# A change to a kernel

A Trainium2 kernel in Tile. Each change is traced through the code before it is run; then its result is given, and at the end why.

## The kernel

This version passes the check below. Lines that stand in the diff are not repeated here, as marked.

~~~python
import numpy as np
from contextlib import ExitStack
import concourse.bass as bass
import concourse.tile as tile
import concourse.bacc as _bacc
from concourse import mybir
from concourse.bass_utils import run_bass_kernel_spmd
from concourse.masks import make_identity
from concourse._compat import with_exitstack
F32 = mybir.dt.float32
BF16 = mybir.dt.bfloat16
I32 = mybir.dt.int32
AF = mybir.ActivationFunctionType
ALU = mybir.AluOpType
PSUM = bass.MemoryType.PSUM
DRAM = bass.MemoryType.DRAM
P = 128
T = 512
DM = 256
DI = 512
NS = 64
# ... lines 22 to 60 stand in the diff
    def w4(name):
        return wk.tile([P, 2, T], F32, tag="w4", name=name, bufs=3)
    def w2(name):
        return wk.tile([P, T], F32, tag="w2", name=name, bufs=4)
    def w1(name):
        return wk.tile([P, T], BF16, tag="w1", name=name, bufs=3)
    def small(name, n):
        return wk.tile([P, n], F32, tag="sm%d" % n, name=name, bufs=4)
    ident = cp.tile([P, P], F32, tag="ident", name="ident")
    make_identity(nc, ident)
    eps = cp.tile([P, 1], F32, tag="eps", name="eps")
    nc.vector.memset(eps, EPS)
    ring = cp.tile([P, NSLOT, 8, T], F32, tag="ring", name="ring")
    win = cp.tile([P, 2, 2 * DI], F32, tag="win", name="win")
    nc.sync.dma_start(win, W_in.rearrange("(k p) n -> p k n", p=P))
    wx = cp.tile([P, 4, 16], F32, tag="wx", name="wx")
    wxp = cp.tile([P, 4, 32], F32, tag="wxp", name="wxp")
    wbc = cp.tile([P, 4, 128], F32, tag="wbc", name="wbc")
    wxv = W_xproj.rearrange("(k p) n -> p k n", p=P)
    nc.sync.dma_start(wx, wxv[:, :, 0:16])
    nc.sync.dma_start(wbc, wxv[:, :, 16:144])
    nc.vector.memset(wxp, 0.0)
    nc.vector.tensor_copy(wxp[:, :, 0:16], wx)
    wdt = cp.tile([P, DI], F32, tag="wdt", name="wdt")
    nc.vector.memset(wdt, 0.0)
    for k in range(4):
        nc.sync.dma_start(wdt[32 * k : 32 * k + 16, :], W_dt)
    wout = cp.tile([P, 4, DM], F32, tag="wout", name="wout")
    nc.sync.dma_start(wout, W_out.rearrange("(k p) n -> p k n", p=P))
    cw = cp.tile([P, 4, 4], F32, tag="cw", name="cw")
    nc.sync.dma_start(cw, conv_w.rearrange("(k p) o t -> p k (o t)", p=P))
    cb = cp.tile([P, 4], F32, tag="cb", name="cb")
    nc.sync.dma_start(cb, conv_b.rearrange("(k p) -> p k", p=P))
    bdt = cp.tile([P, 4], F32, tag="bdt", name="bdt")
    nc.sync.dma_start(bdt, b_dt.rearrange("(k p) -> p k", p=P))
    dd = cp.tile([P, 4], F32, tag="dd", name="dd")
    nc.sync.dma_start(dd, Dp.rearrange("(k p) -> p k", p=P))
    lnw = cp.tile([P, 2], F32, tag="lnw", name="lnw")
    nc.sync.dma_start(lnw, ln_w.rearrange("(k p) -> p k", p=P))
    lnb = cp.tile([P, 2], F32, tag="lnb", name="lnb")
    nc.sync.dma_start(lnb, ln_b.rearrange("(k p) -> p k", p=P))
    selb = cp.tile([96, 16, P], BF16, tag="selb", name="selb")
    sv = sel.rearrange("k p m -> k (p m)")
    for h in range(4):
        st = w2("selst%d" % h)
        nc.sync.dma_start(st[0:96, :], sv[:, h * T : (h + 1) * T])
# ... lines 107 to 114 stand in the diff
    nc.sync.dma_start(
        al.rearrange("p (k n) -> p k n", k=4), A_log.rearrange("(k p) n -> p k n", p=P)
    )
    al2 = w2("al2")[:, 0:256]
    al2v = al2.rearrange("p (j d n) -> p j d n", d=2, j=2)
    nc.vector.tensor_copy(al2v, alv)
    pa = dense_ps("pa")
    for j in range(2):
        nc.tensor.transpose(pa[:, j * P : (j + 1) * P], al2[:, j * P : (j + 1) * P], ident)
    a2f = a2.rearrange("p j n -> p (j n)")
    nc.scalar.activation(a2f, pa[:, 0:256], AF.Exp)
    nc.vector.tensor_scalar(a2f, a2f, -1.0, None, ALU.mult)
    wgu = cp.tile([P, 2, 2 * HID], F32, tag="wgu", name="wgu")
    wd = cp.tile([P, 6, DM], F32, tag="wd", name="wd")
    for m, src in enumerate((w_gate, w_up)):
        for k in range(6):
            ti = wk.tile([P, DM], I32, tag="w2", name="wi%d_%d" % (m, k), bufs=4)
            nc.sync.dma_start(ti, src[k * P : (k + 1) * P, :])
            tf = w2("wf%d_%d" % (m, k))[:, 0:DM]
            nc.vector.tensor_scalar(tf, ti, 1.0 / 127.0, None, ALU.mult)
            pw = dense_ps("pw%d_%d" % (m, k))
            for c in range(2):
                nc.tensor.transpose(
                    pw[:, c * P : (c + 1) * P], tf[:, c * P : (c + 1) * P], ident
                )
            nc.scalar.copy(
                wgu[:, :, m * HID + k * P : m * HID + (k + 1) * P],
                pw[:, 0:256].rearrange("p (c m) -> p c m", c=2),
            )
    for c in range(2):
        for k3 in range(3):
            ti = wk.tile([P, DM], I32, tag="w2", name="wdi%d_%d" % (c, k3), bufs=4)
            nc.sync.dma_start(
                ti, w_down[c * P : (c + 1) * P, k3 * DM : (k3 + 1) * DM]
            )
            tf = w2("wdf%d_%d" % (c, k3))[:, 0:DM]
            nc.vector.tensor_scalar(tf, ti, 1.0 / 127.0, None, ALU.mult)
            pw = dense_ps("pwd%d_%d" % (c, k3))
            for j in range(2):
                nc.tensor.transpose(
                    pw[:, j * P : (j + 1) * P], tf[:, j * P : (j + 1) * P], ident
                )
            nc.scalar.copy(
                wd[:, k3 * 2 : k3 * 2 + 2, c * P : (c + 1) * P],
                pw[:, 0:256].rearrange("p (j m) -> p j m", j=2),
            )
    cz = cp.tile([P, 64, 32], F32, tag="cz", name="cz")
    nc.vector.memset(cz.rearrange("p a b -> p (a b)"), 0.0)
    carry = cp.tile([P, 256], F32, tag="carry", name="carry")
    ctail = cp.tile([P, 4, 3], F32, tag="ctail", name="ctail")
    def layer_stats(src, name):
        mv = wk.tile([P, 4, 2], F32, tag="mv", name="mv" + name, bufs=2)
        for s in range(4):
# ... lines 168 to 409 stand in the diff
        x1 = as_tok(w4("x1" + nm_))
        nc.sync.dma_start(x1, F["rsum"])
        for h in range(2):
            po = dense_ps("po%s_%d" % (nm_, h))
            for s2 in range(2):
                s = h * 2 + s2
                for k in range(4):
                    nc.tensor.matmul(
                        po[:, s2 * DM : (s2 + 1) * DM],
                        y2[:, k, s * P : (s + 1) * P],
                        wout[:, k, :],
# ... lines 421 to 526 stand in the diff
    L0_ffn_w_gate, L0_ffn_w_up, L0_ffn_w_down,
):
    arrays = [
        L0_attn_x, L0_attn_ln_w, L0_attn_ln_b, L0_attn_W_in, L0_attn_conv_w, L0_attn_conv_b,
        L0_attn_W_xproj, L0_attn_W_dt, L0_attn_b_dt, L0_attn_A_log, L0_attn_D, L0_attn_W_out,
        L0_ffn_w_gate, L0_ffn_w_up, L0_ffn_w_down,
    ]
    arrays = [np.ascontiguousarray(a) for a in arrays] + list(layout_constants())
    nc = _bacc.Bacc("TRN2", target_bir_lowering=False, num_devices=1)
    aps = []
    ins = {}
    for i, a in enumerate(arrays):
        name = "in%d" % i
        aps.append(
            nc.dram_tensor(name, a.shape, mybir.dt.from_np(a.dtype), kind="ExternalInput").ap()
        )
        ins[name] = a
    o = nc.dram_tensor("out", L0_attn_x.shape, F32, kind="ExternalOutput").ap()
    with tile.TileContext(nc) as tc:
        mamba_ffn_kernel(tc, *aps, o)
    r = run_bass_kernel_spmd(nc, [ins], core_ids=[0])
    return r.results[0]["out"]
~~~

## The check

Each version is built for the chip and then run in the instruction-level simulator with its race detector on. The run must end, and the outputs must be finite and agree with the reference within bounds. A version can fail by a data race, a semaphore race, a deadlock, NaN or inf, wrong values, a read of memory that it has not written, or a refusal by the build. The simulator fills memory that was never written with NaN and refuses most reads of bytes that still belong to an earlier tile. Tile gives a tile its slot at its first write; tiles of one tag take their slots in the order in which the code first writes them, while other ready work may be reordered; a deadlock over slots is found when the kernel is built.

## Change 1, to the kernel above

~~~diff
--- before.py
+++ after.py
@@ -22,39 +22,47 @@
 HID = 768
 EPS = 1e-5
 NSLOT = 6
-DVE_SHARE = 1
+DVE_PAIRS = 3
+LA = 3
 def layout_constants():
     sel = np.zeros((96, 16, 128), np.float32)
     for s in range(3):
         for d in range(2):
             for p in range(16):
                 sel[s * 32 + d * 16 + p, p, d * 64 : (d + 1) * 64] = 1.0
-    ext = np.zeros((128, 8, 128), np.float32)
+    ext = np.zeros((128, 8, 32), np.float32)
+    perm = np.zeros((128, 128), np.float32)
     for cg in range(4):
         for i in range(2):
             for t in range(8):
                 for d in range(2):
-                    k = cg * 32 + i * 16 + 2 * t + d
-                    ext[k, t, d * 64 + (cg * 2 + i) * 8 + t] = 1.0
-    return sel, ext
+                    c = (t % 2) * 16 + d * 8 + cg * 2 + i
+                    ext[cg * 32 + i * 16 + 2 * t + d, t, c] = 1.0
+                    perm[(t // 2) * 32 + c, d * 64 + (cg * 2 + i) * 8 + t] = 1.0
+    return sel, ext, perm
 @with_exitstack
 def mamba_ffn_kernel(
     ctx: ExitStack,
     tc: tile.TileContext,
     x, ln_w, ln_b, W_in, conv_w, conv_b, W_xproj, W_dt, b_dt, A_log, Dp, W_out,
-    w_gate, w_up, w_down, sel, ext, out,
+    w_gate, w_up, w_down, sel, ext, perm, out,
 ):
     nc = tc.nc
     B, L, _ = x.shape
     NQ = L // T
     cp = ctx.enter_context(tc.tile_pool(name="cp", bufs=1))
     wk = ctx.enter_context(tc.tile_pool(name="wk", bufs=1))
-    pd = ctx.enter_context(tc.tile_pool(name="pd", bufs=2, space=PSUM))
-    pe = ctx.enter_context(tc.tile_pool(name="pe", bufs=3, space=PSUM))
+    pd = ctx.enter_context(tc.tile_pool(name="pd", bufs=1, space=PSUM))
+    pe = ctx.enter_context(tc.tile_pool(name="pe", bufs=4, space=PSUM))
     pc = ctx.enter_context(tc.tile_pool(name="pc", bufs=2, space=PSUM))
     px = ctx.enter_context(tc.tile_pool(name="px", bufs=1, space=PSUM))
     dr = ctx.enter_context(tc.tile_pool(name="dr", bufs=2, space=DRAM))
+    hold = [None]
+    cur = [None]
+    def done():
+        hold[0] = None
     def dense_ps(name):
+        hold[0] = cur[0]
         return pd.tile([P, T], F32, tag="dense", name=name)
     def w8(name):
         return wk.tile([P, 4, T], F32, tag="w8", name=name, bufs=2)
@@ -107,8 +115,10 @@
         nc.vector.tensor_copy(
             selb.rearrange("k p m -> k (p m)")[:, h * T : (h + 1) * T], st[0:96, :]
         )
-    exs = cp.tile([P, 8, P], F32, tag="exs", name="exs")
+    exs = cp.tile([P, 8, 32], F32, tag="exs", name="exs")
     nc.sync.dma_start(exs, ext)
+    prm = cp.tile([P, P], F32, tag="prm", name="prm")
+    nc.sync.dma_start(prm, perm)
     a2 = cp.tile([P, 2, P], F32, tag="a2", name="a2")
     al = w2("al")[:, 0:256]
     alv = al.rearrange("p (d j n) -> p j d n", d=2, j=2)
@@ -168,242 +178,217 @@
             st = wk.tile([P, 6], F32, tag="bst", name="st%s%d" % (name, s), bufs=4)
             nc.vector.bn_stats(st, src[:, s, :])
             nc.vector.bn_aggr(mv[:, s, :], st)
+        return mv
+    def layer_scale(mv, name):
+        ve = small("ve" + name, 4)
+        nc.vector.tensor_scalar(ve, mv[:, :, 1], EPS, None, ALU.add)
         rs = small("rs" + name, 4)
-        nc.scalar.activation(rs, mv[:, :, 1], AF.Ln, bias=eps)
+        nc.scalar.activation(rs, ve, AF.Ln)
         nc.scalar.activation(rs, rs, AF.Exp, scale=-0.5)
+        yield
+        t = small("nt" + name, 4)
+        nc.vector.tensor_tensor(t, rs, rs, ALU.mult)
+        nc.vector.scalar_tensor_tensor(t, t, -0.5, ve, ALU.mult, ALU.mult)
+        nc.vector.scalar_tensor_tensor(rs, t, 1.5, rs, ALU.add, ALU.mult)
         nm = small("nm" + name, 4)
         nc.vector.scalar_tensor_tensor(nm, mv[:, :, 0], -1.0, rs, ALU.mult, ALU.mult)
         return rs, nm
     def as_tok(t):
         return t.rearrange("p a t -> p (a t)").rearrange("p (s c) -> p s c", s=4)
-    def front(b, q, res):
-        nm_ = "%d_%d" % (b, q)
+    def normalise(dst, src, sc):
+        rs, nm = sc
+        for s in range(4):
+            nc.scalar.activation(
+                dst[:, s, :], src[:, s, :], AF.Identity, bias=nm[:, s : s + 1], scale=rs[:, s : s + 1]
+            )
+            if s == 1:
+                yield
+    def to_channels(src, c, name):
+        pt = dense_ps("pt%s_%d" % (name, c))
+        for s in range(4):
+            nc.tensor.transpose(pt[:, s * P : (s + 1) * P], src[:, s, c * P : (c + 1) * P], ident)
+        return pt
+    def front(F):
+        nm_, b, q = F["nm"], F["b"], F["q"]
         xt = as_tok(w4("x" + nm_))
         tok = x[b, q * T : (q + 1) * T, :].rearrange("(s p) c -> p s c", p=P)
         nc.sync.dma_start(xt, tok)
         yield
-        rs, nm = layer_stats(xt, "a" + nm_)
+        yield
+        yield
+        mv = layer_stats(xt, "a" + nm_)
+        sc = yield from layer_scale(mv, "a" + nm_)
         xn = as_tok(w4("xn" + nm_))
-        for s in range(4):
-            nc.scalar.activation(
-                xn[:, s, :], xt[:, s, :], AF.Identity, bias=nm[:, s : s + 1], scale=rs[:, s : s + 1]
-            )
-        yield
-        rs2, nm2 = layer_stats(xn, "b" + nm_)
+        yield
+        yield from normalise(xn, xt, sc)
+        yield
+        mv = layer_stats(xn, "b" + nm_)
+        sc = yield from layer_scale(mv, "b" + nm_)
         nc.vector.tensor_tensor(xt, xt, xn, ALU.add)
         rsum = dr.tile([P, 4, DM], F32, tag="rsum", name="rsum" + nm_)
         nc.sync.dma_start(rsum, xt)
-        for s in range(4):
-            nc.scalar.activation(
-                xn[:, s, :], xn[:, s, :], AF.Identity, bias=nm2[:, s : s + 1], scale=rs2[:, s : s + 1]
-            )
+        yield
+        yield from normalise(xn, xn, sc)
         yield
         xnT = w4("xnT" + nm_)
         for c in range(2):
-            pt = dense_ps("pt%s_%d" % (nm_, c))
-            for s in range(4):
-                nc.tensor.transpose(
-                    pt[:, s * P : (s + 1) * P], xn[:, s, c * P : (c + 1) * P], ident
-                )
+            pt = to_channels(xn, c, "f" + nm_)
+            yield
             nc.scalar.activation(
                 xnT[:, c, :], pt, AF.Identity, bias=lnb[:, c : c + 1], scale=lnw[:, c : c + 1]
             )
-        yield
+            done()
+            yield
+        def inproj(o, k):
+            pi = dense_ps("pi%s_%d" % (nm_, o // P + k))
+            for c in range(2):
+                nc.tensor.matmul(
+                    pi, win[:, c, o + k * P : o + (k + 1) * P], xnT[:, c, :],
+                    start=(c == 0), stop=(c == 1),
+                )
+            return pi
         u = w8("u" + nm_)
         for k in range(4):
-            pi = dense_ps("pi%s_%d" % (nm_, k))
-            for c in range(2):
-                nc.tensor.matmul(
-                    pi, win[:, c, k * P : (k + 1) * P], xnT[:, c, :], start=(c == 0), stop=(c == 1)
-                )
+            pi = inproj(0, k)
             xi = wk.tile([P, T + 3], F32, tag="xi", name="xi%s_%d" % (nm_, k), bufs=1)
             if q == 0:
                 nc.vector.memset(xi[:, 0:3], 0.0)
             else:
                 nc.vector.tensor_copy(xi[:, 0:3], ctail[:, k, :])
+            yield
+            yield
             nc.scalar.copy(xi[:, 3 : T + 3], pi)
             nc.scalar.activation(
                 u[:, k, :], pi, AF.Identity, bias=cb[:, k : k + 1], scale=cw[:, k, 3:4]
             )
+            done()
+            yield
             for j in range(3):
                 nc.vector.scalar_tensor_tensor(
                     u[:, k, :], xi[:, j : j + T], cw[:, k, j : j + 1], u[:, k, :], ALU.mult, ALU.add
                 )
             nc.vector.tensor_copy(ctail[:, k, :], xi[:, T : T + 3])
-            yield
-        for k in range(4):
-            nc.scalar.activation(u[:, k, :], u[:, k, :], AF.Silu)
+        szs = []
+        for h in range(2):
+            sz = w4("sz%s_%d" % (nm_, h))
+            szs.append(sz)
+            for k2 in range(2):
+                pz = inproj(DI, h * 2 + k2)
+                yield
+                yield
+                nc.scalar.copy(sz[:, k2, :], pz)
+                done()
+        nc.scalar.activation(u, u, AF.Silu)
+        for h in range(2):
+            nc.scalar.activation(szs[h], szs[h], AF.Silu)
         yield
         szd = dr.tile([P, 4, T], F32, tag="szd", name="szd" + nm_)
         qd = dr.tile([P, 4, T], F32, tag="qd", name="qd" + nm_)
-        for k in range(4):
-            pz = dense_ps("pz%s_%d" % (nm_, k))
-            for c in range(2):
-                nc.tensor.matmul(
-                    pz, win[:, c, DI + k * P : DI + (k + 1) * P], xnT[:, c, :],
-                    start=(c == 0), stop=(c == 1),
-                )
-            sz = w2("sz%s_%d" % (nm_, k))
-            nc.scalar.activation(sz, pz, AF.Silu)
-            nc.sync.dma_start(szd[:, k, :], sz)
-            qq = w2("qq%s_%d" % (nm_, k))
-            nc.vector.scalar_tensor_tensor(
-                qq, u[:, k, :], dd[:, k : k + 1], sz, ALU.mult, ALU.mult
-            )
-            nc.sync.dma_start(qd[:, k, :], qq)
-        yield
         pb = dense_ps("pb" + nm_)
         for k in range(4):
             nc.tensor.matmul(pb, wbc[:, k, :], u[:, k, :], start=(k == 0), stop=(k == 3))
+            if k == 1:
+                yield
         b2 = wk.tile([P, T], F32, tag="b2", name="b2" + nm_, bufs=2)
         c2 = wk.tile([P, T], F32, tag="c2", name="c2" + nm_, bufs=1)
+        yield
+        yield
         nc.scalar.copy(b2[0:64, :], pb[0:64, :])
         nc.scalar.copy(c2[64:128, :], pb[64:128, :])
+        done()
         nc.sync.dma_start(b2[64:128, :], b2[0:64, :])
         nc.sync.dma_start(c2[0:64, :], c2[64:128, :])
+        yield
         pdt = dense_ps("pdt" + nm_)
         for k in range(4):
             nc.tensor.matmul(
                 pdt[32 * k : 32 * k + 32, :], wxp[:, k, :], u[:, k, :], start=True, stop=True
             )
+        yield
         dtr = w2("dtr" + nm_)
         nc.scalar.copy(dtr, pdt)
+        done()
         yield
         dusc = dr.tile([DI, T], F32, tag="dusc", name="dusc" + nm_)
         dsc = dr.tile([3, DI, T], BF16, tag="dsc", name="dsc" + nm_)
         for k in range(4):
             pv = dense_ps("pv%s_%d" % (nm_, k))
             nc.tensor.matmul(pv, wdt[:, k * P : (k + 1) * P], dtr, start=True, stop=True)
+            yield
             e = w2("e%s_%d" % (nm_, k))
             nc.scalar.activation(e, pv, AF.Abs, bias=bdt[:, k : k + 1])
-            nc.scalar.activation(e, e, AF.Exp, scale=-1.0)
             r = w2("r%s_%d" % (nm_, k))
             nc.scalar.activation(r, pv, AF.Relu, bias=bdt[:, k : k + 1])
+            done()
+            nc.scalar.activation(e, e, AF.Exp, scale=-1.0)
+            yield
             w = w2("w%s_%d" % (nm_, k))
             nc.vector.tensor_scalar(w, e, 1.0, None, ALU.add)
             nc.vector.scalar_tensor_tensor(e, w, -1.0, e, ALU.add, ALU.subtract)
+            yield
             nc.scalar.activation(w, w, AF.Ln)
+            yield
             nc.vector.tensor_tensor(w, w, e, ALU.subtract)
             nc.vector.tensor_tensor(r, r, w, ALU.add)
+            yield
             hi = w1("hi%s_%d" % (nm_, k))
             nc.scalar.copy(hi, r)
+            nc.vector.tensor_tensor(w, r, u[:, k, :], ALU.mult)
+            nc.sync.dma_start(dusc[k * P : (k + 1) * P, :], w)
+            yield
             mid = w1("mid%s_%d" % (nm_, k))
             nc.vector.tensor_tensor(e, r, hi, ALU.subtract)
+            yield
             nc.scalar.copy(mid, e)
+            yield
             lo = w1("lo%s_%d" % (nm_, k))
             nc.vector.tensor_tensor(lo, e, mid, ALU.subtract)
-            nc.vector.tensor_tensor(w, r, u[:, k, :], ALU.mult)
-            nc.sync.dma_start(dusc[k * P : (k + 1) * P, :], w)
             for i, part in enumerate((hi, mid, lo)):
                 nc.sync.dma_start(dsc[i, k * P : (k + 1) * P, :], part)
-            yield
-        res.update(rsum=rsum, szd=szd, qd=qd, b2=b2, c2=c2, dusc=dusc, dsc=dsc)
-    state = {"slot": 0}
-    def load_group(g, F):
-        stk = wk.tile([96, T], BF16, tag="stk", name="stk%s_%d" % (F["nm"], g), bufs=2)
-        dv = F["dsc"].rearrange("s (d p) t -> s d p t", d=2)
-        nc.sync.dma_start(stk, dv[:, :, g * 16 : (g + 1) * 16, :])
-        duv = F["dusc"].rearrange("(d p) t -> d p t", d=2)
-        slots = []
-        for h in range(2):
-            sl = state["slot"]
-            state["slot"] = (sl + 1) % NSLOT
-            slots.append(sl)
-            for d in range(2):
-                src = duv[d, g * 16 + h * 8 : g * 16 + (h + 1) * 8, :].rearrange("p t -> (p t)")
+        F.update(b2=b2, c2=c2, dusc=dusc, dsc=dsc)
+        yield
+        for k in range(4):
+            qq = w2("qq%s_%d" % (nm_, k))
+            nc.vector.scalar_tensor_tensor(
+                qq, u[:, k, :], dd[:, k : k + 1], szs[k // 2][:, k % 2, :], ALU.mult, ALU.mult
+            )
+            nc.sync.dma_start(qd[:, k, :], qq)
+            if k % 2 == 1:
+                nc.sync.dma_start(szd[:, k - 1 : k + 1, :], szs[k // 2])
+            yield
+        F.update(rsum=rsum, szd=szd, qd=qd)
+    def y_half(F, hf):
+        nm_ = F["nm"]
+        if hf == 0:
+            F["y2"] = w8("y2" + nm_)
+        y2 = F["y2"]
+        for rh in range(2):
+            py = dense_ps("py%s_%d_%d" % (nm_, hf, rh))
+            for r in range(4):
+                nc.tensor.matmul(
+                    py[:, r * P : (r + 1) * P], F["yt"][:, rh * 4 + r, :], prm, start=True, stop=True
+                )
+            yv = y2.rearrange("p (d h) t -> p d h t", d=2)[:, :, hf, rh * 256 : (rh + 1) * 256]
+            yv4 = yv.rearrange("p d (r t) -> p d r t", r=4)
+            ld = []
+            for w, d_ in enumerate((F["szd"], F["qd"])):
+                t_ = wk.tile([P, T], F32, tag="yl", name="yl%s_%d_%d_%d" % (nm_, hf, rh, w), bufs=1)
                 nc.sync.dma_start(
-                    ring[d * 64 : (d + 1) * 64, sl].rearrange("p a t -> p (a t)"),
-                    src[None].to_broadcast([64, 8 * T]),
-                )
-        for h in range(2):
-            sl = slots[h]
-            n = DVE_SHARE if h == 1 else 0
-            b2 = F["b2"]
-            for a in range(0, 8 - n, 4):
-                m = min(4, 8 - n - a)
-                v = ring[:, sl, a : a + m, :]
-                nc.gpsimd.tensor_tensor(v, v, b2[:, None, :].to_broadcast([P, m, T]), ALU.mult)
-            if n:
-                v = ring[:, sl, 8 - n : 8, :]
-                nc.vector.tensor_tensor(v, v, b2[:, None, :].to_broadcast([P, n, T]), ALU.mult)
-        return stk, slots
-    def scan_group(g, F, stk, slots):
-        for p in range(16):
-            idx = g * 16 + p
-            pp = pe.tile([P, T], F32, tag="exp", name="pp%s_%d" % (F["nm"], idx))
-            nc.tensor.matmul(pp, selb[:, p, :], stk, start=True, stop=True)
-            nc.scalar.activation(pp, pp, AF.Exp, scale=a2f[:, idx : idx + 1])
-            v = ring[:, slots[p // 8], p % 8, :]
-            init = 0.0 if F["q"] == 0 else carry[:, idx : idx + 1]
-            nc.vector.tensor_tensor_scan(v, pp, v, init, ALU.mult, ALU.add)
-        nc.vector.tensor_copy(
-            carry[:, g * 16 : (g + 1) * 16].rearrange("p (s a) -> p s a", s=2),
-            ring[:, slots[0] : slots[0] + 2, :, T - 1],
-        )
-    def contract_group(g, F, slots):
-        hv = ring[:, slots[0] : slots[0] + 2].rearrange("p s a t -> p (s a) t")
-        if g % 4 == 0:
-            F["ex"] = px.tile([P, 4, 8, 16], F32, tag="ex", name="ex%s_%d" % (F["nm"], g))
-        ex = F["ex"]
-        for hb in range(2):
-            pm = pc.tile([P, 4, P], F32, tag="pm", name="pm%s_%d_%d" % (F["nm"], g, hb))
-            for r in range(4):
-                for k in range(8):
-                    cg, i = (k % 4), k // 4
-                    blk = (hb * 4 + r) * 8 + cg * 2 + i
-                    nc.tensor.matmul(
-                        pm[cg * 32 : cg * 32 + 32, r, :],
-                        cz[:, blk, :],
-                        hv[:, :, blk * 8 : blk * 8 + 8],
-                        start=(i == 0),
-                        stop=(i == 1),
+                    t_.rearrange("p (d t) -> p d t", d=2),
+                    d_.rearrange("p (d h) t -> p d h t", d=2)[:, :, hf, rh * 256 : (rh + 1) * 256],
+                )
+                for _ in range(5):
+                    yield
+                if w == 0:
+                    nc.vector.tensor_tensor(
+                        yv4,
+                        py.rearrange("p (r d t) -> p d r t", r=4, d=2),
+                        t_.rearrange("p (d r t) -> p d r t", d=2, r=4),
+                        ALU.mult,
                     )
-            mm = wk.tile([P, 4, 16, 8], F32, tag="mm", name="mm%s_%d_%d" % (F["nm"], g, hb), bufs=2)
-            nc.scalar.copy(mm.rearrange("p r a t -> p (r a t)"), pm.rearrange("p r m -> p (r m)"))
-            for j in range(8):
-                nc.tensor.matmul(
-                    ex[:, g % 4, hb * 4 : hb * 4 + 4, :],
-                    exs[:, j, :],
-                    mm[:, :, :, j],
-                    start=(j == 0),
-                    stop=(j == 7),
-                )
-        if g % 4 == 3:
-            if g % 8 == 3:
-                F["yt"] = wk.tile([P, 8, P], F32, tag="yt", name="yt%s_%d" % (F["nm"], g), bufs=1)
-            h4 = (g % 8) // 4
-            nc.scalar.copy(
-                F["yt"][:, :, h4 * 64 : (h4 + 1) * 64].rearrange("p r (g a) -> p g r a", g=4), ex
-            )
-        if g % 8 == 7:
-            hf = g // 8
-            if hf == 0:
-                F["y2"] = w8("y2" + F["nm"])
-            y2 = F["y2"]
-            for rh in range(2):
-                py = dense_ps("py%s_%d_%d" % (F["nm"], hf, rh))
-                for r in range(4):
-                    nc.tensor.transpose(
-                        py[:, r * P : (r + 1) * P], F["yt"][:, rh * 4 + r, :], ident
-                    )
-                sz = w2("szl%s_%d_%d" % (F["nm"], hf, rh))
-                qq = w2("ql%s_%d_%d" % (F["nm"], hf, rh))
-                for t_, d_ in ((sz, F["szd"]), (qq, F["qd"])):
-                    nc.sync.dma_start(
-                        t_.rearrange("p (d t) -> p d t", d=2),
-                        d_.rearrange("p (d h) t -> p d h t", d=2)[:, :, hf, rh * 256 : (rh + 1) * 256],
-                    )
-                yv = y2.rearrange("p (d h) t -> p d h t", d=2)[:, :, hf, rh * 256 : (rh + 1) * 256]
-                yv4 = yv.rearrange("p d (r t) -> p d r t", r=4)
-                nc.vector.tensor_tensor(
-                    yv4,
-                    py.rearrange("p (r d t) -> p d r t", r=4, d=2),
-                    sz.rearrange("p (d r t) -> p d r t", d=2, r=4),
-                    ALU.mult,
-                )
-                nc.vector.tensor_tensor(
-                    yv, yv, qq.rearrange("p (d t) -> p d t", d=2), ALU.add
-                )
+                    done()
+                else:
+                    nc.vector.tensor_tensor(yv, yv, t_.rearrange("p (d t) -> p d t", d=2), ALU.add)
     def back(F):
         nm_ = F["nm"]
         y2 = F["y2"]
@@ -421,106 +406,238 @@
                         start=(k == 0),
                         stop=(k == 3),
                     )
+                    if k == 1:
+                        yield
+                yield
+            yield
             xv = x1[:, h * 2 : h * 2 + 2, :]
             nc.vector.tensor_tensor(xv, xv, po.rearrange("p (s c) -> p s c", s=2), ALU.add)
-            yield
-        rs, nm = layer_stats(x1, "c" + nm_)
+            done()
+        mv = layer_stats(x1, "c" + nm_)
+        sc = yield from layer_scale(mv, "c" + nm_)
         xn = as_tok(w4("x1n" + nm_))
-        for s in range(4):
-            nc.scalar.activation(
-                xn[:, s, :], x1[:, s, :], AF.Identity, bias=nm[:, s : s + 1], scale=rs[:, s : s + 1]
-            )
+        yield
+        yield from normalise(xn, x1, sc)
         yield
         xT = w4("x1T" + nm_)
         for c in range(2):
-            pt = dense_ps("pt1%s_%d" % (nm_, c))
-            for s in range(4):
-                nc.tensor.transpose(
-                    pt[:, s * P : (s + 1) * P], xn[:, s, c * P : (c + 1) * P], ident
-                )
+            pt = to_channels(xn, c, "b" + nm_)
+            yield
             nc.scalar.copy(xT[:, c, :], pt)
-        yield
+            done()
+            yield
         hma = w8("hma" + nm_)
         hmb = w4("hmb" + nm_)
-        for k in range(6):
-            pg = dense_ps("pg%s_%d" % (nm_, k))
+        hms = [hma[:, k, :] for k in range(4)] + [hmb[:, k, :] for k in range(2)]
+        def gate_up(o, k):
+            pg = dense_ps("pg%s_%d_%d" % (nm_, o, k))
             for c in range(2):
                 nc.tensor.matmul(
-                    pg, wgu[:, c, k * P : (k + 1) * P], xT[:, c, :], start=(c == 0), stop=(c == 1)
-                )
-            sg = w2("sg%s_%d" % (nm_, k))
-            nc.scalar.activation(sg, pg, AF.Silu)
-            pu = dense_ps("pu%s_%d" % (nm_, k))
-            for c in range(2):
-                nc.tensor.matmul(
-                    pu, wgu[:, c, HID + k * P : HID + (k + 1) * P], xT[:, c, :],
+                    pg, wgu[:, c, o + k * P : o + (k + 1) * P], xT[:, c, :],
                     start=(c == 0), stop=(c == 1),
                 )
-            hm = hma[:, k, :] if k < 4 else hmb[:, k - 4, :]
-            nc.vector.tensor_tensor(hm, sg, pu, ALU.mult)
-            yield
+            return pg
+        for k in range(6):
+            pg = gate_up(0, k)
+            yield
+            yield
+            nc.scalar.copy(hms[k], pg)
+            done()
+        nc.scalar.activation(hma, hma, AF.Silu)
+        nc.scalar.activation(hmb, hmb, AF.Silu)
+        for k in range(6):
+            pu = gate_up(HID, k)
+            yield
+            yield
+            nc.vector.tensor_tensor(hms[k], hms[k], pu, ALU.mult)
+            done()
         tok = out[F["b"], F["q"] * T : (F["q"] + 1) * T, :].rearrange("(s p) c -> p s c", p=P)
         for h in range(2):
             po = dense_ps("pf%s_%d" % (nm_, h))
             for s2 in range(2):
                 s = h * 2 + s2
                 for k in range(6):
-                    hm = hma[:, k] if k < 4 else hmb[:, k - 4]
                     nc.tensor.matmul(
                         po[:, s2 * DM : (s2 + 1) * DM],
-                        hm[:, s * P : (s + 1) * P],
+                        hms[k][:, s * P : (s + 1) * P],
                         wd[:, k, :],
                         start=(k == 0),
                         stop=(k == 5),
                     )
+                    if k % 2 == 1:
+                        yield
+            yield
             xv = x1[:, h * 2 : h * 2 + 2, :]
             nc.vector.tensor_tensor(xv, xv, po.rearrange("p (s c) -> p s c", s=2), ALU.add)
-            yield
+            done()
         nc.sync.dma_start(tok, x1)
+        yield
     def fill_cz(F):
         c2v = F["c2"].rearrange("p (k i t) -> p k i t", i=2, t=8)
         czv = cz.rearrange("p (k i) (j t d) -> p k i j t d", i=2, j=2, d=2)
         for d in range(2):
             for i in range(2):
-                eng = nc.vector
-                eng.tensor_copy(
+                nc.vector.tensor_copy(
                     czv[d * 64 : (d + 1) * 64, :, i, i, :, d],
                     c2v[d * 64 : (d + 1) * 64, :, i, :],
                 )
-    seq = [(b, q) for b in range(B) for q in range(NQ)]
-    def drain(gen):
-        for _ in gen:
-            pass
-    prev = None
-    F = {"nm": "0_0", "b": 0, "q": 0}
-    drain(front(0, 0, F))
-    for n, (b, q) in enumerate(seq):
-        nxt = None
-        gens = []
-        if prev is not None:
-            gens.append(back(prev))
-        if n + 1 < len(seq):
-            nb, nq = seq[n + 1]
-            nxt = {"nm": "%d_%d" % (nb, nq), "b": nb, "q": nq}
-            gens.append(front(nb, nq, nxt))
-        fill_cz(F)
-        pend = []
-        for g in range(16):
-            stk, slots = load_group(g, F)
-            scan_group(g, F, stk, slots)
-            contract_group(g, F, slots)
-            for _ in range(2):
-                while gens:
-                    try:
-                        next(gens[0])
-                        break
-                    except StopIteration:
-                        gens.pop(0)
-        for gen in gens:
-            drain(gen)
-        prev = F
-        F = nxt
-    drain(back(prev))
+    seq = []
+    for b in range(B):
+        for q in range(NQ):
+            seq.append({"nm": "%d_%d" % (b, q), "b": b, "q": q})
+    NG = len(seq) * 16
+    groups = {}
+    def place(G):
+        F, g = seq[G // 16], G % 16
+        s0 = (2 * G) % NSLOT
+        return F, g, s0
+    def load_group(G):
+        F, g, s0 = place(G)
+        stk = wk.tile([96, T], BF16, tag="stk", name="stk%d" % G, bufs=3)
+        dv = F["dsc"].rearrange("s (d p) t -> s d p t", d=2)
+        nc.sync.dma_start(stk, dv[:, :, g * 16 : (g + 1) * 16, :])
+        duv = F["dusc"].rearrange("(d p) t -> d p t", d=2)
+        for a in range(0, 16, 4):
+            src = duv[:, g * 16 + a : g * 16 + a + 4, :].rearrange("d p t -> d (p t)")
+            nc.sync.dma_start(
+                ring[:, s0 + a // 8, a % 8 : a % 8 + 4, :].rearrange("p a t -> p (a t)"),
+                src[:, None, :].to_broadcast([2, 64, 4 * T]),
+            )
+        groups[G] = stk
+    def mult(G, eng, a0, a1):
+        F, g, s0 = place(G)
+        a = a0
+        while a < a1:
+            m = min(4 - a % 4, a1 - a)
+            v = ring[:, s0 + a // 8, a % 8 : a % 8 + m, :]
+            eng.tensor_tensor(v, v, F["b2"][:, None, :].to_broadcast([P, m, T]), ALU.mult)
+            a += m
+    aps = {}
+    def delta_mm(i):
+        G, p = i // 16, i % 16
+        if G >= NG:
+            return
+        pp = pe.tile([P, T], F32, tag="exp", name="pp%d" % i)
+        nc.tensor.matmul(pp, selb[:, p, :], groups[G], start=True, stop=True)
+        aps[i] = pp
+    def exp_step(i):
+        G, p = i // 16, i % 16
+        if G >= NG:
+            return
+        idx = (G % 16) * 16 + p
+        nc.scalar.activation(aps[i], aps[i], AF.Exp, scale=a2f[:, idx : idx + 1])
+    def scan_step(i):
+        G, p = i // 16, i % 16
+        F, g, s0 = place(G)
+        idx = g * 16 + p
+        v = ring[:, s0 + p // 8, p % 8, :]
+        init = 0.0 if F["q"] == 0 else carry[:, idx : idx + 1]
+        nc.vector.tensor_tensor_scan(v, aps.pop(i), v, init, ALU.mult, ALU.add)
+    def carry_out(G):
+        F, g, s0 = place(G)
+        nc.vector.tensor_copy(
+            carry[:, g * 16 : (g + 1) * 16].rearrange("p (s a) -> p s a", s=2),
+            ring[:, s0 : s0 + 2, :, T - 1],
+        )
+    con = {}
+    def contract(G, step):
+        F, g, s0 = place(G)
+        hv = ring[:, s0 : s0 + 2].rearrange("p s a t -> p (s a) t")
+        if step == 0 and g == 0:
+            fill_cz(F)
+        if 1 <= step <= 8:
+            r8 = step - 1
+            hb, r = r8 // 4, r8 % 4
+            if r == 0:
+                con["pm%d" % hb] = pc.tile([P, 4, P], F32, tag="pm", name="pm%d_%d" % (G, hb))
+            pm = con["pm%d" % hb]
+            for k in range(8):
+                cg, i = k % 4, k // 4
+                blk = r8 * 8 + cg * 2 + i
+                nc.tensor.matmul(
+                    pm[cg * 32 : cg * 32 + 32, r, :], cz[:, blk, :], hv[:, :, blk * 8 : blk * 8 + 8],
+                    start=(i == 0), stop=(i == 1),
+                )
+        if step in (5, 9):
+            hb = (step - 5) // 4
+            if hb == 0:
+                con["mm"] = wk.tile([P, 8, 16, 8], F32, tag="mm", name="mm%d" % G, bufs=1)
+            nc.scalar.copy(
+                con["mm"][:, hb * 4 : hb * 4 + 4].rearrange("p r a t -> p (r a t)"),
+                con["pm%d" % hb].rearrange("p r m -> p (r m)"),
+            )
+        if step == 11:
+            if g % 4 == 0:
+                con["ex"] = px.tile([P, 4, 8, 16], F32, tag="ex", name="ex%d" % G)
+            for jl in range(2):
+                for jh in range(4):
+                    nc.tensor.matmul(
+                        con["ex"][jh * 32 : jh * 32 + 32, g % 4, :, :],
+                        exs[:, jh * 2 + jl, :],
+                        con["mm"][:, :, :, jh * 2 + jl],
+                        start=(jl == 0),
+                        stop=(jl == 1),
+                    )
+        if step == 13 and g % 4 == 3:
+            if g % 8 == 3:
+                F["yt"] = wk.tile([P, 8, P], F32, tag="yt", name="yt%d" % G, bufs=1)
+            h4 = (g % 8) // 4
+            nc.scalar.copy(
+                F["yt"][:, :, h4 * 64 : (h4 + 1) * 64].rearrange("p r (g a) -> p g r a", g=4),
+                con["ex"],
+            )
+        if step == 15 and g % 8 == 7:
+            work.insert(0, y_half(F, g // 8))
+            if g == 15:
+                work.insert(1, back(F))
+    work = []
+    def dense_step():
+        while work:
+            if hold[0] is None or hold[0] not in work:
+                cur[0] = work[0]
+            else:
+                cur[0] = hold[0]
+            try:
+                next(cur[0])
+                return
+            except StopIteration:
+                work.remove(cur[0])
+    for _ in front(seq[0]):
+        pass
+    load_group(0)
+    load_group(1)
+    mult(0, nc.gpsimd, 0, 16)
+    for i in range(LA):
+        delta_mm(i)
+    exp_step(0)
+    for G in range(NG + 1):
+        if G % 16 == 0 and G // 16 + 1 < len(seq):
+            work.append(front(seq[G // 16 + 1]))
+        for p in range(16):
+            i = G * 16 + p
+            if G < NG:
+                delta_mm(i + LA)
+                exp_step(i + 1)
+                scan_step(i)
+            if p == 15 and G < NG:
+                carry_out(G)
+            if G > 0:
+                contract(G - 1, p)
+            if p == 0 and G + 1 < NG:
+                mult(G + 1, nc.gpsimd, 0, 16 - DVE_PAIRS)
+            if p == 8 and G + 1 < NG:
+                mult(G + 1, nc.vector, 16 - DVE_PAIRS, 16)
+            if p == 9 and G + 2 < NG:
+                if (G + 2) % 16 == 0:
+                    while len(work) and "dsc" not in seq[(G + 2) // 16]:
+                        dense_step()
+                load_group(G + 2)
+            if p >= 9 or p < 2:
+                dense_step()
+            elif p % 2 == 0:
+                dense_step()
+    while work:
+        dense_step()
 def kernel(
     L0_attn_x, L0_attn_ln_w, L0_attn_ln_b, L0_attn_W_in, L0_attn_conv_w, L0_attn_conv_b,
     L0_attn_W_xproj, L0_attn_W_dt, L0_attn_b_dt, L0_attn_A_log, L0_attn_D, L0_attn_W_out,
~~~

### Trace

1. Diff in order.
   - Constants: `DVE_PAIRS`, `LA`; `ext` is 32 wide; `perm` is new.
   - PSUM pools: `pd` 2→1, `pe` 3→4, `pc` 2, `px` 1. `hold`/`cur`/`done()` are new.
   - `exs` shrinks and `prm` is added.
   - `layer_scale` adds a Newton step and tiles of tag `sm4`. `normalise` and `to_channels` are generators/helpers.
   - `front` has many more yields; `szs` moves to tag `w4` (bufs=3).
   - `y_half` is a generator with tag `yl` (bufs=1).
   - `back` has more yields, and SiLU runs in place.
   - `load_group` is one DMA per four ring columns, with `stk` bufs=3. `mult`, `delta_mm`, `exp_step`, `scan_step` and `contract` are stepped.
   - A `work` list is driven by `dense_step`.

2. PSUM space: 1+4+2+1 = 8 tiles. The largest is [P,512] fp32 = 2048 B, one bank. The Trainium skill (PSUM) gives 8 banks of 2 KiB, so all are used and none is exceeded.

3. New constants. For t=3, d=1, cg=2, i=1: c = 16+8+5 = 29. `exs[:, 3, :]` has jh=1, jl=1, so it lands on partition 32+29 = 61. `perm` puts (3//2)*32+29 = 61 into column 64+5*8+3 = 107, which is the old column d*64+(cg*2+i)*8+t. For t=2 the same jh uses c=13, so the two `jl` matmuls fill different rows and the sum mixes nothing. The mapping agrees.

4. Does `start` in `ex` wipe a partial sum? For each jh, jl=0 then jl=1 run back to back on one quadrant. The next `g % 4` column block starts only after that pair is complete. The skill's PSUM page says bits are cleared, not data, so finished columns stay.

5. Ring reuse. G=0 uses slots 0,1; G=1 uses 2,3; G=2 uses 4,5; G=3 uses 0,1 again. `load_group(3)` is issued at G=1, p=9. `contract(0, step)` reads slots 0,1 at steps 1 to 8, already issued, and `carry_out(0)` came at G=0, p=15. Tile orders the write after those reads. At the last groups `G + 2 < NG` stops the loads.

6. The ring DMA: destination [128, 4*T], source [2, 64, 4*T]; both hold 262144 elements with the same order. The retained `stk` DMA likewise pairs [96,T] with a [3,2,16,T] source, so a difference in rank alone gives no refusal.

7. Look-ahead in `pe`: before `scan_step(i)`, tiles i to i+3 exist, four in all. `delta_mm(i+3)` needs the slot of i-1, whose scan came before it. `delta_mm` at p≥13 uses `groups[G+1]`, loaded at the previous group's p=9. `exp_step(i+1)` at p=15 reaches a tile already made. This closes.

8. The single `dense` slot: can another generator take it before its reader is emitted? `dense_ps` sets `hold[0] = cur[0]`, and `dense_step` keeps choosing that generator until `done()`. In `front(seq[0])` `cur` is None, but nothing else runs. The dense tag alone is guarded.

9. `hold` does not cover tag `w4`, bufs=3. Who holds `w4` when generators switch? `front(seq[G // 16 + 1])` is appended at G=16, p=0 when a third chunk exists. `contract(15, 15)` runs at G=16, p=15, and does `work.insert(0, y_half(...))` and `work.insert(1, back(F))`, ahead of the started front.

10. Is `work` otherwise empty at G=16? `front(seq[1])` needs about 80 steps, and `y_half` of g=7 about 20. A group gives 13 steps (p=0,1,2,4,6,8,9..15). About 100 steps fit before G=16, so `front(seq[2])` starts alone.

11. Steps of `front(seq[2])` at G=16, p = 0,1,2,4,6,8,9,...,14: twelve.
    - Yields 1 to 3 follow the `xt` load, 4 is in `layer_scale`, and 5 follows the new `xn` name.
    - Yields 6 and 7 are the first normalise. 8 is the second scale. 9 follows the `rsum` DMA.
    - Yields 10 and 11 are the second normalise. 12 follows the transposes of c=0 into `pt`.

    At p=15 `hold` still names front, so it copies `pt` into `xnT[:, 0, :]`, calls `done()`, and stops at yield 13.

12. State there. `xt` has had its last read (the `rsum` DMA). `xn` is still needed by `to_channels(xn, 1, ...)`. `xnT` has been written and is needed by `inproj`. Two of three `w4` slots are occupied, and their last readers come later in the code.

13. The next `dense_step` has `hold[0]` None and takes `y_half`, then `back`. `back` writes `x1`, `w4` slot three. Then `xn = as_tok(w4("x1n" + nm_))` and `normalise(xn, x1, sc)` need a fourth. `x1` stays live to the output DMA. So `x1n` must wait for front's `xn` or `xnT`.

14. Could ready work be reordered to free one? Front's c=1 transposes write a new `dense` tile. Tiles of that tag are first written in code order, and `back`'s `pt` tiles come before it. Those read `x1n`, which has no slot. The cycle is: `x1n` waits for `xn` release, that for front's c=1 `pt`, that for back's `pt`, that for `x1n`. `xnT` is no way out: `inproj` also reads its c=1 half, written from the same `pt`.

15. Does an error of a step or two matter? At yield 11 only `xn` would be held; then `x1` and `x1n` fit but `x1T` does not, with `x1` and `x1n` live. The cycle stays. The old loop put `back(prev)` ahead of `front` in `gens`, so it ended before front started.

16. Does a third chunk exist? B and L are not printed. With only two chunks no front is appended at G=16 and the cycle is absent. The use of `ctail`, `carry` and loops over both b and q suggests at least four chunks.

17. Remaining places. `w8`: at `back`, y2 is live and `hma` takes the other slot, while front has not reached `u`. `c2` bufs=1: `fill_cz` at G=16n+1, p=0 precedes the next front's `c2` write. `yl` is used by one generator in sequence. None fails earlier.

18. Weighing: arithmetic, banks and ring close. The slot cycle over `w4` and `dense` holds on every schedule once there are three chunks, and it is met at build time, before any value is compared. A deadlock is expected; the residual doubt is the chunk count.

Verdict before the run: it deadlocks (chance of passing: 17 in 100).

### Result

The version deadlocked.

~~~text
DeadlockException: Deadlock detected!
Tile xi0_2_1_4694 (needed by I-4695, InstTensorCopy from kernel.py::257) is waiting for a slot of tag 'xi' of pool 'wk' (bufs=1); all of that tag's slots are held by xi0_2_0_4620.
Tile x1n0_0_3984 (needed by I-3996, InstActivation from kernel.py::201) is waiting for a slot of tag 'w4' of pool 'wk' (bufs=3); all of that tag's slots are held by x10_0_3800, xn0_2_3383, xnT0_2_3484.
Tile yl0_1_0_0_1_5099 (needed by I-5100, InstDMACopy from kernel.py::376) is waiting for a slot of tag 'yl' of pool 'wk' (bufs=1); all of that tag's slots are held by yl0_1_0_0_0_4995.
Tile yt27_5702 (needed by I-5703, InstTensorCopy from kernel.py::585) is waiting for a slot of tag 'yt' of pool 'wk' (bufs=1); all of that tag's slots are held by yt19_4215.
Tile ex28_5870 (needed by I-5871, InstMatmult from kernel.py::574) is waiting for a slot of tag 'ex' of pool 'px' (bufs=1); all of that tag's slots are held by ex24_5120.
Tile mm29_5966 (needed by I-5967, InstTensorCopy from kernel.py::565) is waiting for a slot of tag 'mm' of pool 'wk' (bufs=1); all of that tag's slots are held by mm28_5801.
Tile pm30_0_6061 (needed by I-6062, InstMatmult from kernel.py::557) is waiting for a slot of tag 'pm' of pool 'pc' (bufs=2); all of that tag's slots are held by pm29_0_5908, pm29_1_5957.
If the tiles on a line above must be live at the same time, raise bufs= for their tag or give some of them another tag.
  line 662, in kernel: with tile.TileContext(nc) as tc:
~~~

## Trying a fix

Steps 9 to 14 found this fault: `x1n0_0_3984` waits for tag 'w4' (bufs=3), held by `x10_0_3800`, `xn0_2_3383` and `xnT0_2_3484`. The repair has to put `back(F)` ahead of the next front before that front starts; moving the append does so without more SBUF.

~~~diff
--- before.py
+++ after.py
@@ -612,6 +612,4 @@
     exp_step(0)
     for G in range(NG + 1):
-        if G % 16 == 0 and G // 16 + 1 < len(seq):
-            work.append(front(seq[G // 16 + 1]))
         for p in range(16):
             i = G * 16 + p
@@ -624,4 +622,6 @@
             if G > 0:
                 contract(G - 1, p)
+            if p == 15 and G % 16 == 0 and G // 16 + 1 < len(seq):
+                work.append(front(seq[G // 16 + 1]))
             if p == 0 and G + 1 < NG:
                 mult(G + 1, nc.gpsimd, 0, 16 - DVE_PAIRS)
~~~

At each chunk boundary `work` becomes `y_half`, `back`, front, about 20, 57 and 79 steps. The first two end before the next `y_half` arrives, and that one takes no `w4` slot. About 176 steps precede the load that needs `dsc`, and its `while` loop drains any shortfall. `w8` then holds only `u` and `y2`, and the DRAM tags hold two chunks. Values and races, hidden so far by the deadlock, are the remaining risk. Chance of passing: 85 in 100.

The patched version passed the check.

The patched version passed, which confirms that a later append cures the cycle for the check; it was not run on a chip. "Has to" is too strong: the message also names a higher `bufs=` for the tag, which was not tried. "At each chunk boundary" is too wide: at G=0 `work` gets front alone, and at the last boundary no front. Given up are twelve dense steps of front before p=15. At G=0 there is no `back`, so the append of `front(seq[1])` could have stayed at p=0.

## Why change 1 failed

The deciding rule is the check's: tiles of one tag are first written in the order in which the code writes them, so a slot freed only behind a later first write of a tag cannot serve a tile that an earlier first write of that tag waits for. Before the change `gens` held `back(prev)` ahead of front, and `next(gens[0])` moved on only when that generator had ended.

On a chip. The build stops while the instructions are being ordered, so no program exists and nothing reaches a chip.

The trace in hindsight. The forecast was right, by the true cause; steps 9 to 14 decided it. Recounted: 13 dense steps per group, 79 yields in front and 20 in `y_half`, so front 0_2 does start alone at G=16.

Step 4 misstates the issue order: `jl` is the outer loop, so the two matmuls of one `jh` are not issued back to back, and three matmuls to other quadrants stand between them. Its conclusion holds, because within one quadrant nothing comes between the pair and `start` clears bits only in the quadrants written.

Step 14's `dense` edge rests on the code and the stated tag order; the message lists no `dense` tile. The result settles step 16's doubt: names with `0_2` show a third chunk. The passes in steps 3 to 8 are consistent with the patched version, which leaves the lines they examine unchanged.

To carry over. When generators that share a small tag are interleaved and one can be inserted ahead of another that has started, count the slots the suspended one still holds at its yield and add the peak of the one that overtakes. Then check whether freeing them needs a first write, of this or another shared tag, that now comes later in code order than one that waits for them.
